# A change to a kernel

A Trainium2 kernel in raw Bass. Each change is traced through the code before it is run; then its result is given, and at the end why.

## The inputs

From the reference program:

~~~python
kernel_name = 'mk_adaln_d1_jaxref_r4_3fa73c'
~~~

The reference program's inputs, by name, type and shape:

~~~text
L0_attn_h_t: float32 [4, 1024, 256]
L0_attn_W_DQ: float32 [256, 32]
L0_attn_b_DQ: float32 [32]
L0_attn_W_UQ: float32 [32, 1024]
L0_attn_b_UQ: float32 [1024]
L0_attn_W_DKV: float32 [256, 32]
L0_attn_b_DKV: float32 [32]
L0_attn_W_UK: float32 [32, 1024]
L0_attn_b_UK: float32 [1024]
L0_attn_W_UV: float32 [32, 1024]
L0_attn_b_UV: float32 [1024]
L0_attn_W_QR: float32 [32, 256]
L0_attn_b_QR: float32 [256]
L0_attn_W_KR: float32 [256, 32]
L0_attn_b_KR: float32 [32]
L0_attn_W_O: float32 [1024, 256]
L0_attn_b_O: float32 [256]
L0_ffn_router_w: float32 [8, 256]
L0_ffn_w1: float32 [8, 256, 1024]
L0_ffn_b1: float32 [8, 1024]
L0_ffn_w2: float32 [8, 1024, 256]
L0_ffn_b2: float32 [8, 256]
L0_c: float32 [4, 256]
L0_wmod: float32 [256, 1536]
~~~

## The kernel

This version passes the check below. Parts that the changes do not touch are left out, as marked.

~~~python
from contextlib import ExitStack
import numpy as np
import concourse.bass as bass
from concourse import mybir
fp32 = mybir.dt.float32
fp16 = mybir.dt.float16
bf16 = mybir.dt.bfloat16
i32 = mybir.dt.int32
u32 = mybir.dt.uint32
ALU = mybir.AluOpType
ACT = mybir.ActivationFunctionType
AX = mybir.AxisListType
P = 128
B, S, D = 4, 1024, 256
H, DK, DC, DR = 8, 128, 32, 32
E, F = 8, 1024
N = B * S
CAP = -(-3 * N // (2 * E))
KD = D // P
ST = S // P
NT = N // P
SLOTS = E * CAP
ET = CAP // P
FT = F // P
# ... lines 25 to 32 left out
FIRST = 4
# ... lines 34 to 36 left out
def adaln_block(nc, h_t, W_DQ, b_DQ, W_UQ, b_UQ, W_DKV, b_DKV, W_UK, b_UK, W_UV, b_UV, W_QR, b_QR,
# ... lines 38 to 42 left out
    weight_rows = nc.dram_tensor("weight_rows", [E * P, 8 * F], fp16).ap()
    tbuf = nc.dram_tensor("tbuf", [N, 2 * D], fp32).ap()
    tbuf_tiles = tbuf.rearrange("(t p) d -> p t d", p=P)
    out_rows = out.rearrange("b s d -> (b s) d")
    kept_gates = nc.dram_tensor("kept_gates", [B, 4 * D], fp32).ap()
    ctx = ExitStack()
    with ctx:
        def sem(name):
            return ctx.enter_context(nc.semaphore(name))
        def sb(scope, name, shape, dt=fp32):
            return scope.enter_context(nc.sbuf_tensor(name, shape, dt))
        def ps(scope, name, shape, dt=fp32):
            return scope.enter_context(nc.psum_tensor(name, shape, dt))
        ident = sb(ctx, "ident", [P, P])
        ident16 = sb(ctx, "ident16", [P, P], fp16)
        upto16 = sb(ctx, "upto16", [P, P], fp16)
        ones16 = sb(ctx, "ones16", [P, P], fp16)
        mod = sb(ctx, "mod", [P, B, 4, D])
# ... lines 61 to 66 stand in the diff
        rev = sb(ctx, "rev", [P, E])
        first_slot = sb(ctx, "first_slot", [P, E])
        trash = sb(ctx, "trash", [P, 1])
        minus_half = sb(ctx, "minus_half", [P, ST])
        lane_of = sb(ctx, "lane_of", [P, P])
        block_of = sb(ctx, "block_of", [P, BLOCKS])
        token_parts = sb(ctx, "token_parts", [P, 2, NT], i32)
        behind = sb(ctx, "behind", [P, LATE, LATE], i32)
        ordinal = sb(ctx, "ordinal", [P, EXTRA], i32)
        row_base = sb(ctx, "row_base", [P, LATE], i32)
        threshold = sb(ctx, "threshold", [P, LATE], i32)
        x1 = sb(ctx, "x1", [P, NT, D])
        gate_of = sb(ctx, "gate_of", [P, NT])
        const_v = sem("const_v")
        def wait_apart(eng, *waits):
            waits = [(sm, value if isinstance(value, int) else eng.compute_val(value)) for sm, value in waits]
            eng.wait_ge(const_v, 1)
# ... lines 84 to 86 left out
        KA = sb(inner, "KA", [P, N], fp16)
        CQ = sb(inner, "CQ", [QROWS + 1, 2, N], fp16)
        KX = sb(inner, "KX", [QROWS + 1, KRING, S], fp16)
        VV = sb(inner, "VV", [P, NT, VP], fp16)
        V32 = sb(inner, "V32", [P, NT, DC + 1])
        GH = sb(inner, "GH", [P, H, QROWS], fp16)
        GL = sb(inner, "GL", [P, H, QROWS], fp16)
        gbias = sb(inner, "gbias", [P, D])
        mz = sb(inner, "mz", [P, 2, ST], fp16)
# ... lines 96 to 100 left out
        xs = x1
# ... lines 102 to 134 left out
        v_ps = ps(one, "v_ps", [P, ST, P], fp16)
# ... lines 136 to 159 left out
        kq_ready = sem("kq_ready")
        hi_done = sem("hi_done")
        lo_done = sem("lo_done")
        v_ready = sem("v_ready")
        v_done = sem("v_done")
        scaled = sem("scaled")
        gbias_done = sem("gbias_done")
        biased = sem("biased")
        SHIFT, COLUMNS, GATES, UQ, UKV, PROJ, BIAS, FOLD, SIDE = 0, 1, 2, 4, 6, 7, 9, 10, 12
        GATE_STEPS = 5
        def prepare(pool, b):
            nc.gpsimd.tensor_tensor(projb[:, b, :, :], proj[:],
                                    mod[:, b, GA, :].unsqueeze(1).broadcast_to([P, KD, D]), ALU.mult).then_inc(scaled, 1)
            if b:
                pool.wait_ge(biased, b)
            nc.gpsimd.tensor_tensor(gbias[:], attn_bias[:], mod[:, b, GA, :], ALU.mult).then_inc(gbias_done, 1)
# ... lines 176 to 181 stand in the diff
                def load(dst, src, sm):
                    sp.dma_start(dst, src).then_inc(sm, 16)
                def load_x(g):
                    load(xs[:, g * GROUP:(g + 1) * GROUP, :], x_tiles[:, g * GROUP:(g + 1) * GROUP, :], x_in[g])
                load(rows[0:64, :], b1.rearrange("e (f p) -> (e f) p", p=P), rows_in)
                load(rows[64:80, :], router_w.rearrange("e (k p) -> (e k) p", p=P), rows_in)
                load_x(0)
                load(wm[:], wmod.rearrange("(k p) n -> p k n", p=P), mod_w_in)
                load_x(1)
                for r in range(3):
                    load(uq[r * DC:(r + 1) * DC, :], W_UQ, up_in)
                    load(qr[r * DC:(r + 1) * DC, :, :], W_QR.rearrange("c (h r) -> c h r", r=DR), up_in)
                for r in range(2):
                    row = b_UQ.rearrange("(a n) -> a n", a=1)
                    load(uq[3 * DC + r:3 * DC + r + 1, :], row, up_in)
                    load(qr[3 * DC + r:3 * DC + r + 1, :, :], b_QR.rearrange("(a h r) -> a h r", a=1, r=DR), up_in)
                load(ukv[0:DC, :], W_UK, up_in)
                load(ukv[DC:2 * DC, :], W_UV, up_in)
                load_x(2)
                load_x(3)
                load(wo[:], W_O.rearrange("(h d) n -> d h n", d=DK), wo_in)
                load(bo[:], b_O.rearrange("(a n) -> a n", a=1), wo_in)
                for g in range(4, NG):
                    load_x(g)
                sp.wait_ge(gate_steps, GATE_STEPS)
                sp.dma_start(kept_gates, gate_row[:].rearrange("b m d -> b (m d)")).then_inc(gates_kept, 16)
# ... lines 208 to 213 stand in the diff
                    ac.dma_start(dst, src).then_inc(sm, 16)
                load(rows[80:88, :], c.rearrange("b (k p) -> (b k) p", p=P), rows_in)
                load(rows[88:96, :], b_UV.rearrange("(h d) -> h d", d=DK), rows_in)
                for r in range(2):
                    load(wk[:, :, r * LR:r * LR + DC], W_DKV.rearrange("(k p) n -> p k n", p=P), latent_in)
                    load(wk[:, :, r * LR + DC:(r + 1) * LR], W_KR.rearrange("(k p) n -> p k n", p=P), latent_in)
                    load(bk[r * LR:r * LR + DC, :], b_DKV.rearrange("(p a) -> p a", a=1), latent_in)
                    load(bk[r * LR + DC:(r + 1) * LR, :], b_KR.rearrange("(p a) -> p a", a=1), latent_in)
                for r in range(3):
                    load(wq[:, :, r * DC:(r + 1) * DC], W_DQ.rearrange("(k p) n -> p k n", p=P), latent_in)
                    load(bq[r * DC:(r + 1) * DC, :], b_DQ.rearrange("(p a) -> p a", a=1), latent_in)
                ac.wait_ge(cols_done, 1)
                nc.scalar.activation(silc[:], cols[:, 80:88].rearrange("p (b k) -> p b k", k=KD),
                                     ACT.Silu).then_inc(silu_done, 1)
                def normalise(g):
                    ac.wait_ge(ln_shift, g + 1)
                    if g >= 4:
                        ac.wait_ge(xT_ready, 2 * (g - 4) + 2)
                    for t in range(GROUP):
                        n = GROUP * g + t
                        nc.scalar.activation(xn[:, g % 4, t, :], xs[:, n, :], ACT.Identity, scale=rstd[:, n:n + 1],
                                             bias=nmr[:, n:n + 1]).then_inc(ln_xn, 1)
                def features(g):
# ... lines 237 to 242 left out
                    for k in range(KD):
                        ac.wait_ge(xT_ready, 2 * g + k + 1)
                        nc.scalar.activation(hT[:, b % 2, k, half * HALF:(half + 1) * HALF], t_ps[k][:],
                                             ACT.Identity, scale=shiftT[:, 2 + k, b:b + 1],
# ... lines 247 to 252 left out
                for b in range(B):
# ... lines 254 to 256 left out
                    nc.scalar.activation(KA[:, b * S:(b + 1) * S], k_ps[:], ACT.Identity, bias=bk[:]).then_inc(hi_done, 1)
# ... lines 258 to 263 left out
                    nc.scalar.activation(CQ[0:3 * DC, 0, b * S:(b + 1) * S], q_ps[0:3 * DC, :], ACT.Identity,
# ... lines 265 to 268 left out
            def _(pool):
                nc.gpsimd.memset(ident[:], 0.0).then_inc(const_p, 1)
# ... lines 271 to 273 left out
                for m in (ident, ident16):
# ... lines 275 to 317 left out
            def _(v):
# ... lines 319 to 329 left out
                def shift_of(g):
                    at = slice(g * GROUP, (g + 1) * GROUP)
                    v.wait_ge(ln_rstd, g + 1)
                    nc.vector.scalar_tensor_tensor(nmr[:, at], mv[:, at, 0], -1.0, rstd[:, at], ALU.mult, ALU.mult).then_inc(ln_shift, 1)
                def side_out(n):
# ... lines 335 to 354 left out
                    else:
                        i = n - FOLD
                        heads = slice(4 * i, 4 * i + 4)
                        nc.vector.tensor_scalar(G[:, heads, :], bank[:].rearrange("p (h c) -> p h c", h=4)[:, :, 0:QROWS],
                                                SCALE, None, ALU.mult).then_inc(side_done, 1)
# ... lines 360 to 363 left out
                def bound_gates():
                    v.wait_ge(side_done, UQ)
                    g = gate_row[:, 0:4:3, :]
                    nc.vector.tensor_scalar(sign[:], g, 0.0, 2.0, ALU.is_ge, ALU.mult).then_inc(gate_steps, 1)
                    nc.vector.scalar_tensor_tensor(size[:], g, -1.0, g, ALU.mult, ALU.max).then_inc(gate_steps, 1)
# ... lines 369 to 371 left out
                    nc.vector.scalar_tensor_tensor(g, sign[:], -1.0, g, ALU.add, ALU.mult).then_inc(gate_steps, 1)
                    nc.vector.tensor_scalar(gate_row[:, CB, :], gate_row[:, CB, :], 1.0, None, ALU.add).then_inc(gate_steps, 1)
# ... lines 374 to 412 left out
                nc.vector.tensor_copy(bvrep[:], cols[:, 88:96].unsqueeze(2).broadcast_to([P, H, P])).then_inc(cols_done, 1)
# ... lines 414 to 444 left out
            def _(te):
                mm = nc.tensor.matmul
                def turn(g):
                    te.wait_ge(ln_xn, GROUP * g + GROUP)
                    for k in range(KD):
# ... lines 450 to 453 left out
                        for t in range(GROUP):
                            last = nc.tensor.transpose(t_ps[k][:, t * P:(t + 1) * P],
                                                       xn[:, g % 4, t, k * P:(k + 1) * P], ident[:])
                        last.then_inc(xT_ready, 1)
                def latent(b, which):
# ... lines 459 to 463 left out
                    for g in range(2):
                        if which == 0:
                            te.wait_ge(hT_ready, 4 * b + 2 * g + 2)
                        for k in range(KD):
                            last = mm(o[0:m, g * HALF:(g + 1) * HALF], w[:, k, :], hT[:, b % 2, k, g * HALF:(g + 1) * HALF],
# ... lines 469 to 477 left out
                def side(n):
# ... lines 479 to 487 left out
                    if n == COLUMNS:
                        for m in range(4):
                            last = nc.tensor.transpose(bank[:, m * B:(m + 1) * B], shift_row[:, m * P:(m + 1) * P], ident[0:B, 0:B])
                    elif n < UQ:
                        c = 0 if n == SHIFT else n - GATES + 1
                        for k in range(KD):
                            last = mm(bank[0:B, :], silc[:, :, k], wm[:, k, c * HALF:(c + 1) * HALF], start=k == 0, stop=k == KD - 1)
                    elif n < UKV:
                        for h in range(4):
                            last = nc.tensor.transpose(bank[:, h * P:h * P + QROWS], uq[:, (4 * (n - UQ) + h) * DK:(4 * (n - UQ) + h + 1) * DK],
                                                       ident[0:QROWS, 0:QROWS])
                    elif n == UKV:
                        for h in range(H):
                            last = nc.tensor.transpose(bank[:, h * 2 * DC:(h + 1) * 2 * DC], ukv[:, h * DK:(h + 1) * DK],
                                                       ident[0:2 * DC, 0:2 * DC])
                    elif n >= FOLD:
                        for i in range(4):
                            h = 4 * (n - FOLD) + i
                            at = slice(i * P, i * P + QROWS)
                            for r in (0, LR):
                                mm(bank[r:r + DC, at], ukvT[:, h, 0:DC], uqT[:, h, 0:QROWS], start=True, stop=True)
                                last = mm(bank[r + DC:r + LR, at], qr[:, h, :], ident[0:QROWS, 0:QROWS], start=True, stop=True)
                    elif n < BIAS:
                        for h in range(4 * (n - PROJ), 4 * (n - PROJ) + 4):
                            r = DC * (h % 4)
                            last = mm(bank[r:r + DC, 0:D], ukvT[:, h, DC:2 * DC], wo[:, h, :], start=True, stop=True)
                    else:
                        for h in range(H):
                            mm(bank[:, 0:D], bvrep[:, h, :], wo[:, h, :], start=h == 0, stop=False)
                        last = mm(bank[:, 0:D], onesrow[:], bo[:], start=False, stop=True)
# ... lines 518 to 520 left out
                nc.tensor.transpose(t_ps[0][:, 0:96], rows[:], ident[0:96, 0:96]).then_inc(turned_rows, 1)
# ... lines 522 to 560 left out
        prob_lo = sb(two, "prob_lo", [P, ST, S], fp16)
# ... lines 562 to 603 left out
        with nc.Block() as block:
            @block.sync
            def _(sp):
                sp.dma_start(CQ[0:QROWS, 1, :], CQ[0:QROWS, 0, :]).then_inc(copied, 16)
                for n in range(HEADS):
                    b = n // H
                    sp.wait_ge(max_done, n + 1)
                    if n >= 2:
                        sp.wait_ge(scores_ready, 2 * ST * (n - 1))
                    sp.dma_start(CQ[QROWS:QROWS + 1, n % 2, b * S:(b + 1) * S].rearrange("a (g t) -> a g t", t=ST),
                                 mz[:, n % 2, :]).then_inc(mrow_in[n % 2], 16)
            @block.tensor
            def _(te):
                mm = nc.tensor.matmul
                def scores(n, k, f):
# ... lines 619 to 624 left out
                    mm(st_ps[i % 2][:], KX[:, n % KRING, k * P:(k + 1) * P],
                       CQ[:, n % 2, b * S + f * HALF:b * S + (f + 1) * HALF], start=True, stop=True).then_inc(scores_ready, 1)
                def maxima(n, j, f):
# ... lines 628 to 635 left out
                    mm(x_ps[i % 3][:], queries_of[:, n % 2, b * P:(b + 1) * P, j],
                       KX[0:QROWS, n % KRING, f * HALF:(f + 1) * HALF], start=True, stop=True).then_inc(smax_ready, 1)
                def keys(n, f):
# ... lines 639 to 642 left out
                    mm(side_ps[0:QROWS, :], GH[:, h, :], KA[:, at], start=True, stop=False)
                    mm(side_ps[0:QROWS, :], GL[:, h, :], KA[:, at], start=False, stop=True).then_inc(k_ready, 1)
                def values(n, k):
# ... lines 646 to 649 left out
                    if k in whole(n):
                        te.wait_ge(exp_done, (n * ST + k) * 2 + 2)
                        for q in range(ST):
                            last = mm(acc_ps[:, q, DC:VC], prob[:, k, q * P:(q + 1) * P], V32[:, b * ST + k, :],
# ... lines 654 to 657 left out
                    for q in range(ST):
                        for i, part in enumerate((prob_top, prob_lo)):
                            last = mm(acc_ps[:, q, 0:VC], part[:, k, q * P:(q + 1) * P], VV[:, b * ST + k, 0:VC],
# ... lines 661 to 676 left out
            def _(ac):
# ... lines 678 to 693 left out
                def normalise(n, t):
# ... lines 695 to 698 left out
                    nc.scalar.activation(o_n[:, b * ST + t, h * DC:(h + 1) * DC], both[:, t, :], ACT.Copy,
                                         scale=rsum[:, t:t + 1]).then_inc(norm_done, 1)
# ... lines 701 to 764 left out
        four = ExitStack()
        whole_weights = sb(four, "whole_weights", [P, 2, KD * F])
        w1f = whole_weights[:, 0].rearrange("p (k f) -> p k f", k=KD)
        w2f = whole_weights[:, 1].rearrange("p (f d) -> p f d", f=FT)
        split = sb(four, "split", [P, 2, 4, KD * F], fp16)
        counts = sb(four, "counts", [P, E])
        fetched = x1[:].rearrange("p t d -> p (t d)").bitcast(fp16).rearrange("p (u w n) -> p u w n", u=2, w=4)
# ... lines 772 to 778 left out
        w1_high = sem("w1_high")
        w2_high = sem("w2_high")
        w1_low = sem("w1_low")
        w2_low = sem("w2_low")
        tokens_out = sem("tokens_out")
        gates_out = [sem(f"gates_out{n}") for n in range(2)]
        rows_out = [sem(f"rows_out{b}") for b in range(B)]
        collected = sem("collected")
        xb_clear = sem("xb_clear")
        xb_in = [sem(f"xb_in{n}") for n in range(FIRST)]
        xb = sb(four, "xb", [P, FIRST, D])
        slot_token = sb(four, "slot_token", [P, BLOCKS], u32)
        def who(e, s):
            return slot_token[:, e * ET + s:e * ET + s + 1]
        def rows_of(e, s):
            nc.gpsimd.indirect_dma_start(
                out=xb[:, s, :], out_offset=None, in_=token_rows,
# ... lines 796 to 805 stand in the diff
        var3 = sb(three, "var3", [P, NT])
        rstd3 = sb(three, "rstd3", [P, NT])
        nmr3 = sb(three, "nmr3", [P, NT])
        top = sb(three, "top", [P, ST])
        below = sb(three, "below", [P, ST, E])
        ex = sb(three, "ex", [P, ST, E])
        ranked = sb(three, "ranked", [P, ST, E])
        best = sb(three, "best", [P, ST])
        onehot = sb(three, "onehot", [P, ST, E], fp16)
        seen = sb(three, "seen", [P, E])
        earlier = sb(three, "earlier", [P, E], fp16)
        picked = sb(three, "picked", [P, ST, E])
        pos = sb(three, "pos", [P, ST])
        start_of = sb(three, "start_of", [P, ST])
        kept = sb(three, "kept", [P, ST])
        slot_f = sb(three, "slot_f", [P, ST])
        moved = sb(three, "moved", [P, ST])
        total = sb(three, "total", [P, ST])
        to_slot = sb(three, "to_slot", [P, ST], i32)
        block_at = sb(three, "block_at", [P, ST], i32)
        lane_at = sb(three, "lane_at", [P, ST])
        block_hot = sb(three, "block_hot", [P, ST, BLOCKS], fp16)
        token_hot = sb(three, "token_hot", [P, 2, ST, BLOCKS], fp16)
        lane_hot = sb(three, "lane_hot", [P, ST, P], fp16)
        oT_ps = [ps(three, f"oT_ps{n}", [P, KD, P]) for n in range(2)]
        a_ps = [ps(three, f"a_ps{n}", [P, HALF]) for n in range(2)]
        tr_ps = [ps(three, f"tr_ps{n}", [P, KD, P]) for n in range(2)]
        lp_ps = [ps(three, f"lp_ps{n}", [P, 3, ST, E]) for n in range(2)]
        table_f = sb(three, "table_f", [P, 2, BLOCKS])
        o_turned = sem("o_turned")
        staged = sem("staged")
        projected = sem("projected")
        x1_done = sem("x1_done")
        stat3 = sem("stat3")
        mean3 = sem("mean3")
        var3_done = sem("var3_done")
        rstd3_done = sem("rstd3_done")
        shift3_done = sem("shift3_done")
        normal3 = sem("normal3")
        scaled3 = sem("scaled3")
        modulated = sem("modulated")
        turned = sem("turned")
# ... lines 848 to 853 stand in the diff
        weighted = sem("weighted")
        NROUTE = 22
# ... lines 856 to 866 stand in the diff
            return g // 2 - 2 if g % 2 == 1 and g >= 5 else None
        with nc.Block() as block:
            @block.sync
# ... lines 870 to 889 stand in the diff
                    ac.wait_ge(o_turned, n + 1)
                    if n >= 2:
                        ac.wait_ge(projected, n - 1)
# ... lines 893 to 901 stand in the diff
                    if n >= 2:
                        ac.wait_ge(logits, n - 1)
                    nc.scalar.activation(hsT[:, n % 2, :, :], tr_ps[n % 2][:], ACT.Copy).then_inc(turned_out, 1)
                def exponentials(b):
                    ac.wait_ge(route, b * NROUTE + R_BELOW)
                    if b:
                        ac.wait_ge(route, (b - 1) * NROUTE + R_TOTAL)
                    nc.scalar.activation(ex[:], below[:], ACT.Exp).then_inc(exps3, 1)
                def weight(n):
                    b = n // ST
                    ac.wait_ge(route, b * NROUTE + R_GATE)
                    if b >= 2:
                        ac.wait_ge(gates_out[b % 2], 16)
                    nc.scalar.activation(gb_row[:, b % 2, n % ST, :], mod[:, b, GB, :], ACT.Copy,
                                         scale=gate_of[:, n:n + 1]).then_inc(weighted, 1)
                stage_heads(0)
                for g, j, n in rounds():
                    if n + 1 < NT:
                        stage_heads(n + 1)
                    if 0 <= n - TURN_LAG - 1 < NT:
                        take_turned(n - TURN_LAG - 1)
                    if 0 <= n - SCALE_LAG < NT:
                        normalise(n - SCALE_LAG)
                    if j == 1 and routed_at(g) is not None:
                        exponentials(routed_at(g))
                    if n - WEIGHT_LAG >= 0:
                        weight(n - WEIGHT_LAG)
                for n in range(NT + 3 * GROUP - WEIGHT_LAG, NT):
                    weight(n)
            @block.gpsimd
            def _(pool):
                def power(g):
                    at = slice(g * GROUP, (g + 1) * GROUP)
                    pool.wait_ge(var3_done, g + 1)
# ... lines 936 to 942 stand in the diff
                nc.gpsimd.memset(xb[:], 0.0).then_inc(xb_clear, 1)
                for g, j, n in rounds():
                    if j == 0 and 0 < g <= NG:
                        power(g - 1)
                    if 0 <= n - SCALE_LAG < NT:
                        multiply(n - SCALE_LAG)
                    if 0 <= n - SCALE_LAG - 1 < NT:
                        add_shift(n - SCALE_LAG - 1)
# ... lines 951 to 956 stand in the diff
                def spread(n):
                    v.wait_ge(x1_done, n + 1)
                    V.bn_stats(st3[:, n, :], x1[:, n, :]).then_inc(stat3, 1)
                def moments(n):
                    v.wait_ge(stat3, n + 1)
                    V.bn_aggr(mv3[:, n, :], st3[:, n, :]).then_inc(mean3, 1)
                def variances(g):
                    at = slice(g * GROUP, (g + 1) * GROUP)
                    v.wait_ge(mean3, (g + 1) * GROUP)
                    V.tensor_scalar(var3[:, at], mv3[:, at, 1], EPS, None, ALU.add).then_inc(var3_done, 1)
                def shifts(g):
                    at = slice(g * GROUP, (g + 1) * GROUP)
                    v.wait_ge(rstd3_done, g + 1)
                    V.scalar_tensor_tensor(nmr3[:, at], mv3[:, at, 0], -1.0, rstd3[:, at], ALU.mult, ALU.mult).then_inc(shift3_done, 1)
                def wide(ap):
                    return ap.unsqueeze(2).broadcast_to([P, ST, E])
                rev_w = rev[:].unsqueeze(1).broadcast_to([P, ST, E])
                first_w = first_slot[:].unsqueeze(1).broadcast_to([P, ST, E])
                def choose(b):
                    lg_ps = lp_ps[b % 2][:, 0, :, :]
# ... lines 977 to 984 left out
                    V.scalar_tensor_tensor(ranked[:], below[:], 0.0, rev_w, ALU.is_equal, ALU.mult).then_inc(route, 1)
                    v.wait_ge(route, at + 3)
                    V.tensor_reduce(best[:], ranked[:], AX.X, ALU.max).then_inc(route, 1)
                def mark(b):
# ... lines 989 to 994 left out
                    V.tensor_tensor(ranked[:], first_w, onehot[:], ALU.mult).then_inc(route, 1)
                    v.wait_ge(route, at + 6)
                    V.tensor_reduce(start_of[:], ranked[:], AX.X, ALU.add).then_inc(route, 1)
                def place(b):
# ... lines 999 to 1001 left out
                    V.tensor_tensor(picked[:], lp_ps[b % 2][:, 1, :, :], onehot[:], ALU.mult).then_inc(route, 1)
# ... lines 1003 to 1013 left out
                def place_rest(b):
# ... lines 1015 to 1019 left out
                    V.scalar_tensor_tensor(moved[:], slot_f[:], trash[:], kept[:], ALU.subtract, ALU.mult).then_inc(route, 1)
# ... lines 1021 to 1027 left out
                    V.scalar_tensor_tensor(lane_at[:], block_at[:], -float(P), to_slot[:], ALU.mult, ALU.add).then_inc(route, 1)
                def blocks(b):
# ... lines 1030 to 1034 left out
                    V.tensor_tensor(block_hot[:], block_of[:].unsqueeze(1).broadcast_to([P, ST, BLOCKS]),
                                    block_at[:].unsqueeze(2).broadcast_to([P, ST, BLOCKS]), ALU.is_equal).then_inc(route, 1)
                    v.wait_ge(route, at + 13)
                    V.tensor_tensor(token_hot[:], block_hot[:].unsqueeze(1).broadcast_to([P, 2, ST, BLOCKS]),
                                    token_parts[:, :, tiles].unsqueeze(3).broadcast_to([P, 2, ST, BLOCKS]), ALU.mult).then_inc(route, 1)
                def lanes(b):
                    at = b * NROUTE + 7
                    v.wait_ge(route, at + 12)
                    V.tensor_tensor(lane_hot[:], lane_of[:].unsqueeze(1).broadcast_to([P, ST, P]),
                                    lane_at[:].unsqueeze(2).broadcast_to([P, ST, P]), ALU.is_equal).then_inc(route, 1)
                def collect(b):
                    found = lp_ps[b % 2][:, 2, :, :].rearrange("p t e -> p (t e)")[:, 0:BLOCKS]
                    v.wait_ge(tabled, b + 1)
                    if b == 0:
                        V.tensor_scalar(table_f[:, 0, :], found, float(N), None, ALU.add).then_inc(collected, 1)
                    else:
                        v.wait_ge(collected, b)
                        to = table_f[:, b % 2, :] if b < B - 1 else slot_token[:]
                        V.tensor_tensor(to, found, table_f[:, (b - 1) % 2, :], ALU.add).then_inc(collected, 1)
# ... lines 1054 to 1059 stand in the diff
                        variances(g - 1)
                    if n < NT:
                        spread(n)
                    if j == 1 and 0 < g <= NG:
                        shifts(g - 1)
                    b = routed_at(g)
                    if b is not None:
                        if j == 0 and b:
                            collect(b - 1)
                        if j == 1:
                            choose(b)
                        if j == 2:
                            mark(b)
                    b = tabled_at(g)
                    if b is not None:
                        (place, place_rest, blocks, lanes)[j](b)
                place(B - 1)
# ... lines 1077 to 1079 left out
                collect(B - 1)
                V.tensor_copy(counts[:], lp_ps[(B - 1) % 2][:, 2, :, :].rearrange("p t e -> p (t e)")[:, BLOCKS:BLOCKS + E]).then_inc(collected, 1)
            @block.tensor
            def _(te):
                mm = nc.tensor.matmul
                def turn_heads(n):
                    if n >= 2:
                        te.wait_ge(staged, n - 1)
                    for k in range(KD):
                        last = nc.tensor.transpose(oT_ps[n % 2][:, k, :], o_n[:, n, k * P:(k + 1) * P], ident[:])
                    last.then_inc(o_turned, 1)
                def project(n):
                    te.wait_ge(staged, n + 1)
                    if n >= 2:
                        te.wait_ge(x1_done, n - 1)
                    for a in range(KD):
# ... lines 1096 to 1106 stand in the diff
                    te.wait_ge(turned_out, n + 1)
# ... lines 1108 to 1115 stand in the diff
                    pos_ps = lp_ps[b % 2][:, 1, :, :]
                    flat = pos_ps.rearrange("p t e -> p (t e)")
                    mm(flat, upto16[:], onehot[:].rearrange("p t e -> p (t e)"), start=True, stop=False)
                    if b:
                        mm(pos_ps, ones16[:], earlier[:].unsqueeze(1).broadcast_to([P, ST, E]), start=False, stop=False)
                    for t in range(ST - 1):
                        last = mm(pos_ps[:, t + 1:ST, :], ones16[:], onehot[:, t, :].unsqueeze(1).broadcast_to([P, ST - 1 - t, E]),
                                  start=False, stop=t == ST - 2)
                    last.then_inc(pos_ready, 1)
                def table(b):
                    te.wait_ge(route, b * NROUTE + R_TOKENS)
                    found = lp_ps[b % 2][:, 2, :, :].rearrange("p t e -> p (t e)")[:, 0:BLOCKS]
                    for t in range(ST):
                        for part in range(2):
                            last = mm(found, lane_hot[:, t, :], token_hot[:, part, t, :],
                                      start=t == 0 and part == 0, stop=t == ST - 1 and part == 1)
                    if b == B - 1:
                        last = mm(lp_ps[b % 2][:, 2, :, :].rearrange("p t e -> p (t e)")[:, BLOCKS:BLOCKS + E], ones16[:], earlier[:],
                                  start=True, stop=True)
# ... lines 1135 to 1140 stand in the diff
                    if n < NT:
                        project(n)
                    if 0 <= n - TURN_LAG - 2 < NT:
                        route_logits(n - TURN_LAG - 2)
                    if 0 <= n - TURN_LAG < NT:
                        turn(n - TURN_LAG)
                    if j == 3 and routed_at(g) is not None:
                        positions(routed_at(g))
                    if j == 0 and routed_at(g):
                        table(routed_at(g) - 1)
                table(B - 1)
        three.close()
        latents.close()
# ... lines 1154 to 1160 stand in the diff
        xe = sb(four, "xe", [P, EXTRA, D])
        xeh = sb(four, "xeh", [P, 2, KD, P], fp16)
        xel = sb(four, "xel", [P, 2, KD, P], fp16)
        act_f = sb(four, "act_f", [P, 3, HALF])
        act_h = sb(four, "act_h", [P, FT, HALF], fp16)
        act_l = sb(four, "act_l", [P, FT, HALF], fp16)
        aeh = sb(four, "aeh", [P, 2, 2, 4, P], fp16)
        ael = sb(four, "ael", [P, 2, 2, 4, P], fp16)
        tb = sb(four, "tb", [P, FIRST, 2 * D])
        yo = sb(four, "yo", [P, FIRST, D])
        b2x = sb(four, "b2x", [P, D])
        notbehind = sb(four, "notbehind", [P, LATE, LATE])
        inuse = sb(four, "inuse", [P, LATE])
        before = sb(four, "before", [P, LATE, LATE])
        rank = sb(four, "rank", [P, LATE])
        rank_of = sb(four, "rank_of", [P, LATE])
# ... lines 1177 to 1213 left out
        PLAN_TOKENS, PLAN_ROWS, PLAN_OWN, PLAN_ALL = 10, 13, 16, 19
        def owner(i):
            if i < TILES:
                return who(i // FIRST, i % FIRST)
            return extra_token[:, i - TILES:i - TILES + 1]
        def extra_weights(r):
            return (fetched[:, 0], fetched[:, 1], whole_weights[:].rearrange("p u n -> p (u n)").bitcast(fp16).rearrange("p (w n) -> p w n", w=4),
                    spare[:], split[:, 0], split[:, 1])[r % PLACES]
        with nc.Block() as block:
            @block.sync
            def _(sp):
                def offset_of(e):
                    if e >= 2:
                        sp.wait_ge(y_based, FIRST * (e - 1))
                    sp.dma_start(b2w[:, e % 2, :], b2[e:e + 1, :].broadcast_to([P, D])).then_inc(b2_in[e % 2], 16)
                def store(e):
# ... lines 1230 to 1235 stand in the diff
                    sp.wait_ge(w2_low, e)
                    sp.dma_start(w2f[:], w2_e[e]).then_inc(w2_in, 16)
                    store(e - 1)
                    if e >= 2:
                        offset_of(e)
                sp.wait_ge(w1_low, E)
                sp.wait_ge(w2_low, E)
                store(E - 1)
                for s in range(FIRST):
                    sp.wait_ge(returned[s], 16 * (ALL // FIRST))
            @block.gpsimd
            def _(pool):
                def fetch(i):
                    s = i % FIRST
                    if i >= FIRST:
                        pool.wait_ge(y_whole, i - FIRST + 1)
# ... lines 1252 to 1284 left out
                for b in range(B):
                    pool.wait_ge(rows_out[b], 16)
# ... lines 1287 to 1295 left out
                for n in range(2):
                    pool.wait_ge(gates_out[n], 16 * B // 2)
# ... lines 1298 to 1331 left out
            def _(ac):
# ... lines 1333 to 1385 left out
                for n in range(2):
                    ac.wait_ge(gates_out[n], 16 * B // 2)
# ... lines 1388 to 1411 left out
            def _(v):
                V = nc.vector
                def plan():
                    V.tensor_single_scalar(notbehind[:], behind[:], 0, ALU.is_ge).then_inc(planned, 1)
                    V.tensor_tensor(inuse[:].rearrange("p (e i) -> p e i", e=E), counts[:].unsqueeze(2).broadcast_to([P, E, ET - FIRST]),
                                    threshold[:].rearrange("p (e i) -> p e i", e=E), ALU.is_gt).then_inc(planned, 1)
                    v.wait_ge(planned, 2)
                    V.tensor_tensor(before[:], notbehind[:], inuse[:].unsqueeze(1).broadcast_to([P, LATE, LATE]), ALU.mult).then_inc(planned, 1)
# ... lines 1420 to 1422 left out
                    V.tensor_tensor(rank_of[:], rank[:], inuse[:], ALU.mult).then_inc(planned, 1)
                    v.wait_ge(planned, 5)
                    V.tensor_tensor(hot[:], rank_of[:].unsqueeze(1).broadcast_to([P, EXTRA, LATE]),
                                    ordinal[:].unsqueeze(2).broadcast_to([P, EXTRA, LATE]), ALU.is_equal).then_inc(planned, 1)
# ... lines 1427 to 1429 left out
                    V.tensor_tensor(by_tile[:], hot[:], late_token[:].unsqueeze(1).broadcast_to([P, EXTRA, LATE]), ALU.mult).then_inc(planned, 1)
# ... lines 1431 to 1434 left out
                    V.tensor_tensor(by_tile[:], hot[:], row_base[:].unsqueeze(1).broadcast_to([P, EXTRA, LATE]), ALU.mult).then_inc(planned, 1)
# ... lines 1436 to 1439 left out
                    V.tensor_tensor(diagonal[:], row_sum[:], ident[:, 0:EXTRA], ALU.mult).then_inc(planned, 1)
# ... lines 1441 to 1443 left out
                    V.tensor_scalar(own_expert[:], own_base[:], 1.0 / P, None, ALU.mult).then_inc(planned, 1)
# ... lines 1445 to 1447 left out
                    V.tensor_tensor(b1_terms[:], b1T.rearrange("p e f -> p f e").unsqueeze(1).broadcast_to([P, EXTRA, FT, E]),
                                    expert_hot[:].unsqueeze(2).broadcast_to([P, EXTRA, FT, E]), ALU.mult).then_inc(planned, 1)
# ... lines 1450 to 1483 left out
                def gate(e, s):
# ... lines 1485 to 1487 left out
                    V.tensor_tensor(yo[:, s, :], yo[:, s, :], tb[:, s, D:2 * D], ALU.mult).then_inc(y_gated, 1)
                def extra_gate(r):
# ... lines 1490 to 1494 left out
                    V.tensor_tensor(yo[:, s, :], y_ps[i % 2][:, 0:D], tb[:, s, D:2 * D], ALU.mult).then_inc(y_gated, 1)
# ... lines 1496 to 1503 left out
                for n in range(2):
                    v.wait_ge(gates_out[n], 16 * B // 2)
# ... lines 1506 to 1533 left out
            def _(te):
                mm = nc.tensor.matmul
                def turn(e, k):
                    i = KD * e + k
                    if k == 0:
                        for s in range(FIRST):
                            te.wait_ge(xb_in[s], 16 * (e + 1))
                    if i >= 2:
                        te.wait_ge(xl_done, i - 1)
                    for s in range(FIRST):
                        last = nc.tensor.transpose(xt_ps[k][:, s * P:(s + 1) * P], xb[:, s, k * P:(k + 1) * P], ident[:])
                    last.then_inc(xt_ready, 1)
                def extra_turn(r):
                    te.wait_ge(xe_in[r], 16)
                    te.wait_ge(xl_done, KD * E + r - 1)
                    for k in range(KD):
                        last = nc.tensor.transpose(xt_ps[r % 2][:, k * P:(k + 1) * P], xe[:, r, k * P:(k + 1) * P], ident[:])
                    last.then_inc(xt_ready, 1)
                def up(e, f):
# ... lines 1553 to 1559 left out
                    for w, x, c in ((w1h, xh, 0), (w1h, xl, 1), (w1l, xh, 2)):
                        for k in range(KD):
                            last = mm(g_ps4[i % RINGS][:], w[:, k, f * P:(f + 1) * P], x[:, e % 2, k, :],
                                      start=c == 0 and k == 0, stop=c == 2 and k == KD - 1)
                    last.then_inc(up_ready, 1)
                def extra_up(r):
# ... lines 1566 to 1568 left out
                    for f in range(FT):
# ... lines 1570 to 1572 left out
                        for w, x, c in ((w1h, xeh, 0), (w1h, xel, 1), (w1l, xeh, 2)):
                            for k in range(KD):
                                last = mm(g_ps4[i % RINGS][:, f % 4 * P:(f % 4 + 1) * P], w[:, k, f * P:(f + 1) * P], x[:, r % 2, k, :],
# ... lines 1576 to 1578 left out
                def down(e, s):
# ... lines 1580 to 1585 left out
                    for f in range(FT):
                        if s == 0:
                            te.wait_ge(act_low, FT * e + f + 1)
                        for x, w, c in ((act_h, w2h, 0), (act_h, w2l, 1), (act_l, w2h, 2)):
                            last = mm(y_ps[s % 2][:, 0:D], x[:, f, s * P:(s + 1) * P], w[:, f, :],
                                      start=c == 0 and f == 0, stop=c == 2 and f == FT - 1)
                    last.then_inc(y_ready, 1)
                def extra_down(r):
# ... lines 1594 to 1601 left out
                    mm(y_ps[i % 2][:, 0:D], ident[0:LATE, r:r + 1].broadcast_to([LATE, P]), b2x[0:LATE, :], start=True, stop=False)
                    te.wait_ge(act_low, FT * E + 2 * r + 2)
                    for f in range(FT):
                        for x, w, c in ((aeh, w2h, 0), (aeh, w2l, 1), (ael, w2h, 2)):
                            last = mm(y_ps[i % 2][:, 0:D], x[:, r % 2, f // 4, f % 4, :], w[:, f, :],
# ... lines 1607 to 1644 left out
~~~

## The check

Each version is built for the chip and then run in the instruction-level simulator with its race detector on. The run must end, and the outputs must be finite and agree with the reference within bounds. A version can fail by a data race, a semaphore race, a deadlock, NaN or inf, wrong values, a read of memory that it has not written, or a refusal by the build. The simulator fills memory that was never written with NaN and refuses most reads of bytes that still belong to an earlier tile. The race detector takes semaphore waits and drains, with what follows from them, as order. Queue order serves between TensorE's matmuls and transposes, except in the row-tile case below; on another engine it does not order a compute instruction's write after an earlier compute instruction's read, whatever the distance. It also counts as data races, when nothing orders them, two engines on one PSUM bank and 32-partition quadrant, reads included; two matmuls from different row tiles of one tiling mode into one bank and quadrant; and two Pool instructions in which different Q7 cores both read or both write the same 16 partitions, the cores being counted from each operand's start partition. A wait on an engine's compute instruction covers its earlier compute instructions. Most reads of SBUF or PSUM bytes last written under another tensor's name are refused, padding included.

## Change 1, to the kernel above

~~~diff
--- before.py
+++ after.py
@@ -61,6 +61,9 @@
         GA, SB_, CB, GB = range(4)
         proj = sb(ctx, "proj", [P, KD, D])
         attn_bias = sb(ctx, "attn_bias", [P, D])
+        mod_rows = sb(ctx, "mod_rows", [4 * B, P])
+        router_b = sb(ctx, "router_b", [P, B, KD, E])
+        shift_cols = sb(ctx, "shift_cols", [P, B, KD])
         cols = sb(ctx, "cols", [P, 96])
         b1T = cols[:, 0:64].rearrange("p (e f) -> p e f", e=E)
         rwT = cols[:, 64:80].rearrange("p (e k) -> p k e", e=E)
@@ -176,6 +179,7 @@
             pool.wait_ge(gbias_done, b + 1)
             nc.gpsimd.tensor_tensor(x1[:, b * ST:(b + 1) * ST, :], x1[:, b * ST:(b + 1) * ST, :],
                                     gbias[:].unsqueeze(1).broadcast_to([P, ST, D]), ALU.add).then_inc(biased, 1)
+        mod_rows_in = sem("mod_rows_in")
         with nc.Block() as block:
             @block.sync
             def _(sp):
@@ -208,6 +212,9 @@
                 sp.wait_ge(gates_kept, 16)
                 sp.dma_start(mod[:].rearrange("p b m d -> p (b m d)"),
                              kept_gates.rearrange("(a b) n -> a (b n)", a=1).broadcast_to([P, B * 4 * D])).then_inc(mod_in, 16)
+                for b in range(B):
+                    sp.dma_start(mod_rows[4 * b:4 * b + 4, :],
+                                 kept_gates[b, SB_ * D:(CB + 1) * D].rearrange("(r p) -> r p", p=P)).then_inc(mod_rows_in, 16)
             @block.scalar
             def _(ac):
                 def load(dst, src, sm):
@@ -796,10 +803,13 @@
                 in_offset=bass.IndirectOffsetOnAxis(ap=who(e, s), axis=0),
                 bounds_check=N - 1, oob_is_err=False).then_inc(xb_in[s], 16)
         HS = 3 * ST
+        HN = 4
+        spare = sb(four, "spare", [P, 4, KD * F], fp16)
+        gb_row = spare[:].rearrange("p w n -> p (w n)").bitcast(fp32).rearrange("p (a t d) -> p a t d", a=2, t=ST)
         three = ExitStack()
         stage = sb(three, "stage", [P, 2, KD, P])
         hs = sb(three, "hs", [P, HS, D])
-        gb_row = sb(three, "gb_row", [P, 2, ST, D])
+        hn = sb(three, "hn", [P, HN, D])
         hsT = sb(three, "hsT", [P, 2, KD, P])
         st3 = sb(three, "st3", [P, NT, 6])
         mv3 = sb(three, "mv3", [P, NT, 2])
@@ -848,6 +858,8 @@
         turned_out = sem("turned_out")
         logits = sem("logits")
         exps3 = sem("exps3")
+        mod_turned = sem("mod_turned")
+        router_done = sem("router_done")
         route = sem("route")
         pos_ready = sem("pos_ready")
         tabled = sem("tabled")
@@ -856,11 +868,14 @@
         R_BELOW, R_ONEHOT, R_TOTAL, R_GATE, R_TOKENS = 2, 5, 14, 16, 22
         GROUP = 4
         NG = NT // GROUP
-        SCALE_LAG, TURN_LAG, WEIGHT_LAG = 6, 8, 22
+        SCALE_LAG, TURN_LAG, WEIGHT_LAG = 6, 7, 22
         def rounds():
             for g in range(NG + 3):
                 for j in range(GROUP):
                     yield g, j, GROUP * g + j
+        def gates(sp, b):
+            sp.wait_ge(weighted, (b + 1) * ST)
+            sp.dma_start(tbuf_tiles[:, b * ST:(b + 1) * ST, D:2 * D], gb_row[:, b % 2, :, :]).then_inc(gates_out[b % 2], 16)
         def routed_at(g):
             return g // 2 - 2 if g % 2 == 0 and g >= 4 else None
         def tabled_at(g):
@@ -870,20 +885,15 @@
             def _(sp):
                 sp.dma_start(w1f[:], w1_e[0]).then_inc(w1_in, 16)
                 sp.dma_start(w2f[:], w2_e[0]).then_inc(w2_in, 16)
-                def gates(b):
-                    sp.wait_ge(weighted, (b + 1) * ST)
-                    sp.dma_start(tbuf_tiles[:, b * ST:(b + 1) * ST, D:2 * D], gb_row[:, b % 2, :, :]).then_inc(gates_out[b % 2], 16)
                 for b in range(B):
                     tiles = slice(b * ST, (b + 1) * ST)
                     sp.wait_ge(x1_done, (b + 1) * ST)
                     sp.dma_start(out_tiles[:, tiles, :], x1[:, tiles, :]).then_inc(tokens_out, 16)
                     sp.dma_start(tbuf_tiles[:, tiles, 0:D], x1[:, tiles, :]).then_inc(tokens_out, 16)
                     if b >= 2:
-                        gates(b - 2)
+                        gates(sp, b - 2)
                     sp.wait_ge(modulated, (b + 1) * ST)
                     sp.dma_start(token_tiles[:, tiles, :], hs[:, b * ST % HS:b * ST % HS + ST, :]).then_inc(rows_out[b], 16)
-                for b in range(B - 2, B):
-                    gates(b)
             @block.scalar
             def _(ac):
                 def stage_heads(n):
@@ -893,9 +903,10 @@
                     nc.scalar.activation(stage[:, n % 2, :, :], oT_ps[n % 2][:], ACT.Copy).then_inc(staged, 1)
                 def normalise(n):
                     ac.wait_ge(shift3_done, n // GROUP + 1)
-                    if n == HS:
-                        ac.wait_ge(rows_out[0], 16)
-                    nc.scalar.activation(hs[:, n % HS, :], x1[:, n, :], ACT.Identity, scale=rstd3[:, n:n + 1],
+                    if n >= HN:
+                        ac.wait_ge(turned, n - HN + 1)
+                        ac.wait_ge(scaled3, n - HN + 1)
+                    nc.scalar.activation(hn[:, n % HN, :], x1[:, n, :], ACT.Identity, scale=rstd3[:, n:n + 1],
                                          bias=nmr3[:, n:n + 1]).then_inc(normal3, 1)
                 def take_turned(n):
                     ac.wait_ge(turned, n + 1)
@@ -936,7 +947,9 @@
                     nc.gpsimd.tensor_tensor(rstd3[:, at], var3[:, at], minus_half[:, 0:GROUP], ALU.pow).then_inc(rstd3_done, 1)
                 def multiply(n):
                     pool.wait_ge(normal3, n + 1)
-                    nc.gpsimd.tensor_tensor(hs[:, n % HS, :], hs[:, n % HS, :], mod[:, n // ST, CB, :], ALU.mult).then_inc(scaled3, 1)
+                    if n == HS:
+                        pool.wait_ge(rows_out[0], 16)
+                    nc.gpsimd.tensor_tensor(hs[:, n % HS, :], hn[:, n % HN, :], mod[:, n // ST, CB, :], ALU.mult).then_inc(scaled3, 1)
                 def add_shift(n):
                     pool.wait_ge(scaled3, n + 1)
                     nc.gpsimd.tensor_tensor(hs[:, n % HS, :], hs[:, n % HS, :], mod[:, n // ST, SB_, :], ALU.add).then_inc(modulated, 1)
@@ -951,6 +964,12 @@
             @block.vector
             def _(v):
                 V = nc.vector
+                def router_of_batches():
+                    by_batch = tr_ps[0][:, 0, 0:4 * B].rearrange("p (b m k) -> p b m k", m=2, k=KD)
+                    v.wait_ge(mod_turned, 1)
+                    V.tensor_copy(shift_cols[:], by_batch[:, :, 0, :]).then_inc(router_done, 1)
+                    V.tensor_tensor(router_b[:], by_batch[:, :, 1, :].unsqueeze(3).broadcast_to([P, B, KD, E]),
+                                    rwT.unsqueeze(1).broadcast_to([P, B, KD, E]), ALU.mult).then_inc(router_done, 1)
                 def residual(n):
                     v.wait_ge(projected, n + 1)
                     V.tensor_tensor(x1[:, n, :], a_ps[n % 2][:, 0:D], x1[:, n, :], ALU.add).then_inc(x1_done, 1)
@@ -1054,6 +1073,8 @@
                 for g, j, n in rounds():
                     if n < NT:
                         residual(n)
+                    if n == 0:
+                        router_of_batches()
                     if 0 < n <= NT:
                         moments(n - 1)
                     if j == 0 and 0 < g <= NG:
@@ -1096,11 +1117,13 @@
                         last = mm(a_ps[n % 2][:, 0:D], stage[:, n % 2, a, :], projb[:, n // ST, a, :], start=a == 0, stop=a == KD - 1)
                     last.then_inc(projected, 1)
                 def turn(n):
-                    te.wait_ge(modulated, n + 1)
+                    te.wait_ge(normal3, n + 1)
                     if n >= 2:
                         te.wait_ge(turned_out, n - 1)
+                    if n == 0:
+                        te.wait_ge(router_done, 2)
                     for k in range(KD):
-                        last = nc.tensor.transpose(tr_ps[n % 2][:, k, :], hs[:, n % HS, k * P:(k + 1) * P], ident[:])
+                        last = nc.tensor.transpose(tr_ps[n % 2][:, k, :], hn[:, n % HN, k * P:(k + 1) * P], ident[:])
                     last.then_inc(turned, 1)
                 def route_logits(n):
                     b, t = n // ST, n % ST
@@ -1108,8 +1131,13 @@
                     if t == 0 and b >= 2:
                         te.wait_ge(route, (b - 1) * NROUTE)
                         te.wait_ge(collected, b - 1)
+                    if t == 0:
+                        for k in range(KD):
+                            mm(lp_ps[b % 2][:, 0, :, :], shift_cols[:, b, k:k + 1].broadcast_to([P, P]),
+                               rwT[:, k, :].unsqueeze(1).broadcast_to([P, ST, E]), start=k == 0, stop=False)
                     for k in range(KD):
-                        last = mm(lp_ps[b % 2][:, 0, t, :], hsT[:, n % 2, k, :], rwT[:, k, :], start=k == 0, stop=k == KD - 1)
+                        last = mm(lp_ps[b % 2][:, 0, t, :], hsT[:, n % 2, k, :], router_b[:, b, k, :], start=False,
+                                  stop=t == ST - 1 and k == KD - 1)
                     last.then_inc(logits, 1)
                 def positions(b):
                     te.wait_ge(route, b * NROUTE + R_ONEHOT)
@@ -1135,6 +1163,8 @@
                     last.then_inc(tabled, 1)
                 turn_heads(0)
                 turn_heads(1)
+                te.wait_ge(mod_rows_in, 16 * B)
+                nc.tensor.transpose(tr_ps[0][:, 0, 0:4 * B], mod_rows[:], ident[0:4 * B, 0:4 * B]).then_inc(mod_turned, 1)
                 for g, j, n in rounds():
                     if n + 2 < NT:
                         turn_heads(n + 2)
@@ -1154,7 +1184,6 @@
         TILES = E * FIRST
         ALL = TILES + EXTRA
         RINGS, PLACES = 4, 6
-        spare = sb(four, "spare", [P, 4, KD * F], fp16)
         b2w = sb(four, "b2w", [P, 2, D])
         xh = sb(four, "xh", [P, 2, KD, HALF], fp16)
         xl = sb(four, "xl", [P, 2, KD, HALF], fp16)
@@ -1230,6 +1259,10 @@
                     sp.dma_start(weight_rows[e * P:(e + 1) * P, :], split[:, e % 2].rearrange("p w n -> p (w n)")).then_inc(stored[e % 2], 16)
                 offset_of(0)
                 offset_of(1)
+                for s in range(FIRST):
+                    sp.wait_ge(xb_in[s], 16)
+                for b in range(B - 2, B):
+                    gates(sp, b)
                 for e in range(1, E):
                     sp.wait_ge(w1_low, e)
                     sp.dma_start(w1f[:], w1_e[e]).then_inc(w1_in, 16)
~~~

### Trace

1. The diff in order.
 - New ctx tensors `mod_rows` [16,128], `router_b` [P,4,2,8] and `shift_cols` [P,4,2]; new semaphore `mod_rows_in`.
 - Four sync DMAs from `kept_gates` into `mod_rows`.
 - `spare` moves up into block three's time, and `gb_row` becomes an fp32 view of it. `hn` [P,4,D] is new.
 - Semaphores `mod_turned` and `router_done`; `TURN_LAG` 8 to 7; `gates` hoisted.
 - The last two `gates` leave block three's sync queue.
 - `normalise` writes `hn`; `multiply` reads `hn` and writes `hs`, and takes over the `rows_out[0]` wait.
 - Vector `router_of_batches`; `turn` transposes `hn`; `route_logits` adds a shift term and uses `router_b`.
 - A transpose of `mod_rows` into `tr_ps[0]`.
 - The final block's sync waits `xb_in` and issues `gates` 2 and 3.

2. `mod_rows`. The DMA reads `kept_gates[b, SB_ * D:(CB + 1) * D]`, elements 256 to 767, which is 512 = 4 rows of 128. Rows 4b..4b+3 are SB k=0, SB k=1, CB k=0, CB k=1. The producer store is covered by `sp.wait_ge(gates_kept, 16)`. Four DMAs raise `mod_rows_in` to 64 and TensorE waits `16 * B` = 64, the full total, so no partial count serves. All 16 rows are written before the read.

3. Turned values. The transpose puts [128,16] in `tr_ps[0][:, 0, 0:16]`, with column 4b+2m+k. The view `"p (b m k)"` agrees: m=0 is shift, m=1 is scale. `gate_row[:, CB, :]` gets +1.0 before the kept copy (`gate_steps` 5), so CB is the full multiplier. Logits become hn·(CB*rw) + SB·rw, which equals (hn*CB+SB)·rw.

4. Legality of the Vector ops. `router_b` takes one PSUM input and one SBUF input, three free dims each, fp32. The Trainium skill's PSUM page allows at most one PSUM tensor input for VectorE, and that holds. The output has 64 elements in matching shape [4,2,8].

5. Does the `tr_ps[0]` reuse collide? Vector waits `mod_turned` 1; `turn(0)` waits `router_done` 2, after both Vector reads. `turn(1)` uses `tr_ps[1]`; `turn(2)` follows in queue order. ScalarE reads only after `turned`. The same wait covers `shift_cols` and `router_b` for all later matmuls. Closed.

6. Startup cycle? TensorE does `turn_heads(0)`, `turn_heads(1)`, the transpose, `turn_heads(2)`, then `project(0)`. Vector's `residual(0)` precedes `router_of_batches` and waits `projected` 1, which needs nothing from Vector. `turn(0)` comes at n=7. No cycle.

7. The `hn` ring. `normalise(4)` waits `turned` 1 and `scaled3` 1, so tile 0 has been read by both TensorE and Pool. `normalise(31)` waits 28 on each, and tile 27 shares slot 3. The counts are exact. Rounds: `normalise(r-6)` at round r needs `turn(r-10)`, TensorE round r-3, and `multiply(r-10)`, Pool round r-4. `turn(r-10)` needs `turned_out` r-11, given at ScalarE round r-4. All lie behind, so the ring does not stall. The smaller lag still puts `turn(n-7)` after `normalise(n-6)` by one round.

8. The `hs` slots. `multiply(24)` writes slot 0 after `rows_out[0]` 16; tiles 24 to 31 reuse slots 0 to 7, all of batch 0. `add_shift` waits `scaled3`. TensorE no longer reads `hs`, so dropping its `modulated` wait loses nothing; sync still waits on it.

9. The accumulation groups in `lp_ps`. The skill's PSUM page says that a first matmul clears the bits of the whole bank in its quadrants. Does another group start in that bank while the eight-tile logits group is open? Logits of batch 0 run in rounds 9 to 16, batch 1 in 17 to 24, batch 2 in 25 to 32, batch 3 in 33 to 40. `positions(0)` is round 19, `positions(1)` 27, `table(0)` 24, `table(1)` 32, `table(2)` 40. Bank 0 holds batches 0 and 2: `table(0)` at 24 precedes logits 2 at 25. Bank 1: `table(1)` at 32 precedes logits 3 at 33. `table(2)` at 40 is in bank 0 while logits 3 end in bank 1. No group is broken.

10. The shift term covers columns of all eight tiles: k=0 with start overwrites, k=1 adds, then each tile adds its own 8 columns. At b=2 the start waits `route` 22 and `collected` 1, so batch 0's results have been used. Only the last slice carries `stop=True`; `stop` has no hardware effect by the same page, and `positions` closes its group with a matmul on the last tile's columns only. The values hold.

11. `gb_row`: 2·8·256·4 = 16384 bytes; `spare` is 4·2048·2 = 16384. Writer and reader share the name `spare`. `weight` for batches 2 and 3 waits `gates_out` 16, from `gates(sp, 0)` and `gates(sp, 1)` still in block three. Gates 2 and 3 read in the final block, after `weighted` 24 and 32.

12. Is `spare` overwritten before those reads? Its printed use is `extra_weights` place 3. Pool, ScalarE and Vector each wait `gates_out[n]` at 32 (`16 * B // 2`). The loads themselves are left out.

13. Deadlock of the late gates? Sync now waits `xb_in[s]` 16 first. Pool waits `rows_out`, runs lines 1287 to 1295, then waits `gates_out`. The first `rows_of` calls are left out; if they came after the `gates_out` wait, a cycle would follow. Nothing printed says so, and those rows need only `token_rows`, `slot_token` and `xb`, none produced after the gates. TensorE waits `xb_in` 16·(e+1); if Pool issues the second fill only after `xt_ready` increments that TensorE makes behind the first of those waits, the second fill follows the first and threshold 16 stays sound.

14. Space: `hn` adds 4 KiB to phase three, ctx adds 512+256+32 bytes throughout, and `gb_row` trades evenly for `spare`. The total cannot be formed from the printed lines. If the final block's tensors reuse three's start, `b2w` (2 KiB) falls on `stage` (2 KiB), which no DMA reads; what falls on `hs`, from `xh` on, is written after `xb_in`, which follows `rows_out`.

15. The riskiest access is the late DMA out of `spare`, closed by the 32-count `gates_out` waits, with the unseen place of `rows_of` as the remaining doubt. The long logits group closes by the round numbers. The forecast is a pass.

Verdict before the run: it passes the check (chance of passing: 80 in 100).

### Result

The version passed the check.

## Why change 1 passed

A near version was refused by the build:

~~~text
AssertionError: ran out of SBUF while allocating tensor notbehind (dt.float32[128, 16, 16]); need 1024B, have 864B (base=228480, top=229344)
  line 1675, in kernel: adaln_block(nc, *args, result)
  line 1201, in adaln_block: notbehind = sb(four, "notbehind", [P, LATE, LATE])
  line 53, in sb: return scope.enter_context(nc.sbuf_tensor(name, shape, dt))
~~~

From that version to this one:

~~~diff
--- before.py
+++ after.py
@@ -805,5 +805,6 @@
         HS = 3 * ST
         HN = 4
-        gb_row = sb(four, "gb_row", [P, 2, ST, D])
+        spare = sb(four, "spare", [P, 4, KD * F], fp16)
+        gb_row = spare[:].rearrange("p w n -> p (w n)").bitcast(fp32).rearrange("p (a t d) -> p a t d", a=2, t=ST)
         three = ExitStack()
         stage = sb(three, "stage", [P, 2, KD, P])
@@ -1184,5 +1185,4 @@
         ALL = TILES + EXTRA
         RINGS, PLACES = 4, 6
-        spare = sb(four, "spare", [P, 4, KD * F], fp16)
         b2w = sb(four, "b2w", [P, 2, D])
         xh = sb(four, "xh", [P, 2, KD, HALF], fp16)
~~~

The easiest place to break was SBUF space in the final block. The last two `gates` now run there, so `gb_row` must outlive `three` and belongs to `four`, which also holds `spare`. Each takes 16384 bytes per partition: 2·8·256·4 and 4·2048·2.

The near version gave `gb_row` its own tensor in `four` and still allocated `spare` later. The build stopped at `notbehind`: 1024 B needed, 864 B left (229344 − 228480).

Here `spare` is allocated once, before `three`, and `gb_row = spare[:].rearrange(...)` is its fp32 view. By this arithmetic the same point has a base of 212096, leaving 17248 B; the pass shows that the rest fits. The rule, that live tensors must fit, comes from the message.

Sharing adds a reuse hazard: `spare` is also `extra_weights` place 3. The printed waits `wait_ge(gates_out[n], 16 * B // 2)` on Pool, ScalarE and Vector ask for 32. Each semaphore receives 16 from each of two stores, so 32 means that both have landed. Which printed wait precedes the load into `spare` stands in omitted lines; the run found no race.

On a chip. No chip run of this version is shown, and a pass in the simulator leaves that open.

The trace in hindsight. The forecast was right. Steps 11 and 12 decided the new sharing: equal 16384-byte sizes, one name, and the 32-count waits. Step 14 recounts correctly (4096 B for `hn`, 800 B in `ctx`), but left the final block's total open, and step 15 ranked the late DMA above space, where the near version broke. 

Steps 12, 13 and 14 rested on left-out lines: the load into `spare`, the place of the first `rows_of` calls, and the space total. Step 9 took the two `lp_ps` tensors to lie in separate banks, a guess about placement; its round numbers recount correctly. The pass settles these doubts, the first three for the simulator only: no cycle, no reported race, values within bounds and enough space.

To carry over. When a buffer's last reads move past the close of its scope, count its bytes against the later block's allocations. If it shares bytes with a later tensor, check that that tensor's first writer waits for the full count of the buffer's outgoing DMAs.
